# A change to a kernel

A Trainium2 kernel in raw Bass. Each change is traced through the code before it is run; then its result is given, and at the end why.

## The inputs

From the reference program:

~~~python
kernel_name = 'mk_seq_postln_d1_jaxref_r8_d81b5e'
_drawn_inputs = setup_inputs
def setup_inputs(seed: int=0):
    np.random.seed(seed)
    _w = jnp.asarray
    def _L0_attn_setup():
        import jax, jax.numpy as jnp
        import numpy as np
        D_MODEL = 128
        D_STATE = 128
        BATCH = 8
        SEQ = 512
        key = jax.random.key(seed)
        ks = jax.random.split(key, 10)
        s = 0.1
        return {'x': jax.random.normal(ks[0], (BATCH, SEQ, D_MODEL), dtype=jnp.float32), 'Wi': jax.random.normal(ks[1], (D_STATE, D_MODEL), dtype=jnp.float32) * 0.02, 'bi': jnp.zeros((D_STATE,), dtype=jnp.float32), 'Ws': jax.random.normal(ks[2], (D_STATE, D_MODEL), dtype=jnp.float32) * 0.02, 'bs': jnp.zeros((D_STATE,), dtype=jnp.float32), 'Wo': jax.random.normal(ks[3], (D_MODEL, D_STATE), dtype=jnp.float32) * 0.02, 'bo': jnp.zeros((D_MODEL,), dtype=jnp.float32), 'A': jax.random.normal(ks[4], (D_STATE, D_STATE), dtype=jnp.float32) * s, 'B': jax.random.normal(ks[5], (D_STATE, D_STATE), dtype=jnp.float32) * s, 'C': jax.random.normal(ks[6], (D_STATE, D_STATE), dtype=jnp.float32) * s}
    _L0_attn_in = _L0_attn_setup()
    def _L0_ffn_setup():
        import jax, jax.numpy as jnp
        import numpy as np
        DIM = 128
        HIDDEN = 384
        SCALE = 1.0 / 127.0
        def _dequant(w_int, dtype):
            return w_int.astype(dtype) * jnp.asarray(SCALE, dtype)
        key = jax.random.key(seed)
        k_x, k_g, k_u, k_d = jax.random.split(key, 4)
        x = jax.random.normal(k_x, (4, 256, DIM), dtype=jnp.float32)
        w_gate = jax.random.randint(k_g, (HIDDEN, DIM), -127, 128, dtype=jnp.int32)
        w_up = jax.random.randint(k_u, (HIDDEN, DIM), -127, 128, dtype=jnp.int32)
        w_down = jax.random.randint(k_d, (DIM, HIDDEN), -127, 128, dtype=jnp.int32)
        return {'x': x, 'w_gate': w_gate, 'w_up': w_up, 'w_down': w_down}
    _L0_ffn_in = _L0_ffn_setup()
    _d = {'L0_attn_x': _L0_attn_in['x'], 'L0_attn_Wi': _L0_attn_in['Wi'], 'L0_attn_bi': _L0_attn_in['bi'], 'L0_attn_Ws': _L0_attn_in['Ws'], 'L0_attn_bs': _L0_attn_in['bs'], 'L0_attn_Wo': _L0_attn_in['Wo'], 'L0_attn_bo': _L0_attn_in['bo'], 'L0_attn_A': _L0_attn_in['A'], 'L0_attn_B': _L0_attn_in['B'], 'L0_attn_C': _L0_attn_in['C'], 'L0_ffn_w_gate': _L0_ffn_in['w_gate'], 'L0_ffn_w_up': _L0_ffn_in['w_up'], 'L0_ffn_w_down': _L0_ffn_in['w_down']}
    _x0 = _d['L0_attn_x']
    _d['L0_attn_x'] = jax.random.normal(jax.random.fold_in(jax.random.key(seed), 1), (8, 512, 128), dtype=_x0.dtype)
    del _x0
    return _d
def setup_inputs(seed=0):
    import zlib
    import numpy as np
    out = dict(_drawn_inputs(seed))
    spreads = {'L0_attn_bi': (0.0, 0.1), 'L0_attn_bs': (0.0, 0.1), 'L0_attn_bo': (0.0, 0.1)}
    factors = {}
    for name, (base, spread) in spreads.items():
        noise = np.random.default_rng([zlib.crc32(name.encode()), seed]).standard_normal(out[name].shape)
        drawn = base * np.exp(spread * noise) if base else spread * noise
        out[name] = jnp.asarray(drawn.astype(out[name].dtype))
    for name, factor in factors.items():
        out[name] = (out[name] * factor).astype(out[name].dtype)
    return out
~~~

## The kernel

This version passes the check below. Parts that the changes do not touch are left out, as marked.

~~~python
import concourse.bass as bass
from concourse import mybir
from contextlib import ExitStack
BATCH, SEQ, D, HIDDEN = 8, 512, 128, 384
STEPS = 16
BLK = STEPS * BATCH
NBLK = SEQ // STEPS
HT = HIDDEN // D
EPS = 1e-5
SCALE = 1.0 / 127.0
RSQRT_MAGIC = 0x5F3759DF - 0x40000000 - 0x00400000
NEWTON = 3
X_EARLY = 8
X_CHUNKS = [(0, BLK), (BLK, 2 * BLK), (2 * BLK, 4 * BLK), (4 * BLK, X_EARLY * BLK),
            (X_EARLY * BLK, SEQ * BATCH)]
EARLY = 72
LATE = BLK - EARLY
EPS_COLUMN = (D * EPS) ** 0.5
WARM = 512
COLS = 32
HEAD = 40
def post_ln_recurrent_block(nc, x_t, w_chain, w_out, bo_row, w_gate_up, w_down, out):
    fp32, int32 = mybir.dt.float32, mybir.dt.int32
    ALU = mybir.AluOpType
    TANH = mybir.ActivationFunctionType.Tanh
    SQUARE = mybir.ActivationFunctionType.Square
    COPY = mybir.ActivationFunctionType.Copy
    ctx = ExitStack()
    with ctx:
        def sb(name, shape, dt=fp32):
            return ctx.enter_context(nc.sbuf_tensor(name, shape, dt))
        def bank(name):
            return ctx.enter_context(nc.psum_tensor(name, [128, 512], fp32))
        def sem(name):
            return ctx.enter_context(nc.semaphore(name))
        x_sb = sb("x_sb", [D, SEQ * BATCH])
        wc = sb("wc", [D, 4 * D + 2])
        A_T, B_T, Wi, Ws = (wc[:, i * D:(i + 1) * D] for i in range(4))
# ... lines 39 to 47 left out
        AWs_T, BWi_T = prev_x_T[:, 0:D], prev_x_T[:, D:2 * D]
# ... lines 49 to 54 left out
        warm = nc.const_aps.tensor(1.0, [128, 512], mybir.dt.bfloat16)
# ... lines 56 to 81 left out
        last_eps = sb("last_eps", [BLK, 1])
        raw_gate = sb("raw_gate", [D, HT, LATE])
        gate_late, both_late = sb("gate_late", [D, HT, LATE]), sb("both_late", [D, HT, LATE])
        th_late = sb("th_late", [D, HT, LATE])
        gt_early = sb("gt_early", [D, HT, EARLY])
        hid_last = sb("hid_last", [D, HT, BLK])
        pre = [bank("pre_even"), bank("pre_odd")]
        mix_bank = [bank("mix_even"), bank("mix_odd")]
        gate_ps, up_ps, down_ps = (bank(n) for n in ("gate_ps", "up_ps", "down_ps"))
        warm_ps = bank("warm_ps")
        def mix(parity):
            return mix_bank[parity][:, 0:D]
        def x1T(parity):
            return mix_bank[parity][:, D:D + BLK]
        def z(k, i, parity):
            at = i * BATCH
            if isinstance(k, int) and k == 0 and i == 0:
                return mix_bank[0][:, 0:BATCH]
            if isinstance(k, int) and k == 0 and at < HEAD:
                return pre[1][:, at:at + BATCH]
            return pre[parity][:, at:at + BATCH]
        last_sum_T = pre[0][:, 0:BLK]
        late_sum = mix_bank[0][0:LATE, 0:D + 1]
        early_mean = mix_bank[1][0:EARLY, 0:1]
        early_roots = mix_bank[1][:, D:D + EARLY]
        late_roots = mix_bank[1][:, 2 * D:2 * D + LATE]
        late_gate = pre[1][:, 0:HT * LATE]
        late_up = mix_bank[0][:, 2 * D:2 * D + HT * LATE]
        last_down = warm_ps
        bwi_loaded, aws_loaded, wo_loaded, ffn_loaded = sem("bwi_loaded"), sem("aws_loaded"), sem("wo_loaded"), sem("ffn_loaded")
        x_loaded = [sem(f"x_loaded{i}") for i in range(len(X_CHUNKS))]
        consts_ready = sem("consts_ready")
        products = sem("products")
        folded = sem("folded")
        centred = sem("centred")
        weights_ready = sem("weights_ready")
        x_blk_ready = sem("x_blk_ready")
        x_blk_used = sem("x_blk_used")
        z_ready = sem("z_ready")
        h_ready = sem("h_ready")
        mix_ready = sem("mix_ready")
        x1_ready = sem("x1_ready")
        x1T_ready, x1T_copied = sem("x1T_ready"), sem("x1T_copied")
        gate_ready, up_ready = sem("gate_ready"), sem("up_ready")
        th_ready = sem("th_ready")
        hid_ready = sem("hid_ready")
        down_ready = sem("down_ready")
        y_ready = sem("y_ready")
        y_stored = [sem("y_stored_even"), sem("y_stored_odd")]
        dve_step = sem("dve_step")
        var_ready, root_ready = sem("var_ready"), sem("root_ready")
        squares_ready = sem("squares_ready")
        early_squares_ready, early_mean_ready = sem("early_squares_ready"), sem("early_mean_ready")
        sum_T_ready, sum_T_copied = sem("sum_T_ready"), sem("sum_T_copied")
        roots_spread = sem("roots_spread")
        late_gate_ready, raw_copied, gate_scaled = sem("late_gate_ready"), sem("raw_copied"), sem("gate_scaled")
        last_eps_ready = sem("last_eps_ready")
        LAST = NBLK - 1
        block = ctx.enter_context(nc.Block())
        @block.sync
        def _(sp):
# ... lines 143 to 146 left out
            a, b = X_CHUNKS[1]
            sp.dma_start(x_sb[:, a:b], x_t[:, a:b]).then_inc(x_loaded[1], 16)
            sp.dma_start(wo[:], w_out[:, :]).then_inc(wo_loaded, 16)
            sp.dma_start(bo_sb[:], bo_row[:, :]).then_inc(wo_loaded, 16)
# ... lines 151 to 154 left out
            a, b = X_CHUNKS[2]
            sp.dma_start(x_sb[:, a:b], x_t[:, a:b]).then_inc(x_loaded[2], 16)
            sp.wait_ge(h_ready, 19)
            a, b = X_CHUNKS[3]
            sp.dma_start(x_sb[:, a:b], x_t[:, a:b]).then_inc(x_loaded[3], 16)
            def store(k, parity):
                sp.wait_ge(y_ready, k + 2)
                sp.dma_start(out[bass.ds(k * BLK, BLK), :], y[:, parity, :]).then_inc(y_stored[parity], 16)
# ... lines 163 to 166 left out
            a, b = X_CHUNKS[4]
            sp.dma_start(x_sb[:, a:b], x_t[:, a:b]).then_inc(x_loaded[4], 16)
            with nc.sync.Fori(2, NBLK // 2 - 1) as j:
                store(j * 2, 0)
# ... lines 171 to 176 left out
        def _(pool):
# ... lines 178 to 195 left out
            pool.wait_ge(consts_ready, 12)
            def copy_x(k, parity, first=False):
                if not first:
                    pool.wait_ge(x_blk_used, k - 1)
                if first and parity == 0:
                    nc.gpsimd.tensor_copy(x_blk[:, parity, BATCH:BATCH + BLK],
                                          x_sb[:, 0:BLK]).then_inc(x_blk_ready, 1)
                else:
                    nc.gpsimd.tensor_copy(x_blk[:, parity, :],
                                          x_sb[:, bass.ds(k * BLK - BATCH, BATCH + BLK)]
                                          ).then_inc(x_blk_ready, 1)
            pool.wait_ge(x_loaded[0], 16)
            copy_x(0, 0, first=True)
            pool.wait_ge(x_loaded[1], 16)
            copy_x(1, 1, first=True)
            pool.wait_ge(x_loaded[2], 16)
            copy_x(2, 0)
# ... lines 213 to 221 left out
            def power(n, rows, var):
                nc.gpsimd.tensor_tensor(root[0:rows, n:n + 1], var, minus_half[0:rows, :],
                                        ALU.pow).then_inc(root_ready, 1)
# ... lines 225 to 229 left out
            pool.wait_ge(squares_ready, 1)
            power(3, LATE, square_sum[0:LATE, 0, :])
            pool.wait_ge(var_ready, 4)
            power(4, BLK, mean_var[:, 2, 1:2])
            pool.wait_ge(squares_ready, 2)
            power(5, BLK, square_sum[:, 1, :])
        @block.scalar
        def _(act):
            a, b = X_CHUNKS[0]
            act.dma_start(wc[:, 2 * D:3 * D], w_chain[:, 2 * D:3 * D]).then_inc(bwi_loaded, 16)
            act.dma_start(wc[:, 3 * D:4 * D + 2], w_chain[:, 3 * D:4 * D + 2]).then_inc(aws_loaded, 16)
            act.dma_start(x_sb[:, a:b], x_t[:, a:b]).then_inc(x_loaded[0], 16)
            nc.scalar.preload_act_table(TANH)
            def chain_tanh(k, i, parity):
                act.wait_ge(z_ready, k * STEPS + i + 1)
                nc.scalar.activation(h[:, parity, i * BATCH:(i + 1) * BATCH],
                                     z(k, i, parity), TANH).then_inc(h_ready, 1)
            def gate_tanh(k, j):
                act.wait_ge(gate_ready, k + 1)
                nc.scalar.activation(th[:, j, :], gate_ps[:, j * BLK:(j + 1) * BLK], TANH,
                                     scale=0.5).then_inc(th_ready, 1)
            def period(k, parity, ffn=True):
                for i in range(STEPS):
                    chain_tanh(k, i, parity)
                    if ffn and 10 <= i < 10 + HT:
                        gate_tanh(k - 1, i - 10)
# ... lines 256 to 265 left out
            def square_sums(n, rows, v):
                nc.scalar.activation(squares[0:rows, n, :], v, SQUARE, scale=D ** -0.5,
                                     accum_out=square_sum[0:rows, n, :]).then_inc(squares_ready, 1)
            act.wait_ge(gate_ready, LAST + 1)
            nc.scalar.activation(th[:, :, 0:EARLY], gate_ps[:, 0:HT * BLK].rearrange(
                "p (j n) -> p j n", j=HT)[:, :, 0:EARLY], TANH, scale=0.5).then_inc(th_ready, 1)
            act.wait_ge(mix_ready, LAST + 1)
            square_sums(0, LATE, late_sum)
            act.wait_ge(late_gate_ready, 1)
            nc.scalar.activation(raw_gate[:], late_gate.rearrange("p (j n) -> p j n", j=HT),
                                 COPY).then_inc(raw_copied, 1)
            act.wait_ge(gate_scaled, 1)
            nc.scalar.activation(th_late[:, 0, :], gate_late[:, 0, :], TANH, scale=0.5).then_inc(th_ready, 1)
            act.wait_ge(gate_scaled, 2)
            nc.scalar.activation(th_late[:, 1:HT, :], gate_late[:, 1:HT, :], TANH, scale=0.5).then_inc(th_ready, 1)
            act.wait_ge(down_ready, LAST + 1)
            square_sums(1, BLK, last_down[:, 0:D + 1])
        @block.tensor
        def _(pe):
            def mm(out, lhsT, rhs, start, stop):
                for c in range(0, D, COLS):
                    last = nc.tensor.matmul(out[c:c + COLS, :], lhsT[:, c:c + COLS], rhs,
                                            start=start, stop=stop, skip_group_check=True)
                return last
            def chain_step(k, i, parity):
                at = i * BATCH
                rhs = h[:, parity, at - BATCH:at] if i else h[:, 1 - parity, BLK - BATCH:BLK]
                pe.wait_ge(h_ready, k * STEPS + i)
                mm(z(k, i, parity), A_T, rhs, start=False,
                   stop=True).then_inc(z_ready, 1)
            def pre_x(k, parity):
                pe.wait_ge(x_blk_ready, k + 1)
                mm(pre[parity][:, 0:BLK], BWi_T, x_blk[:, parity, BATCH:BATCH + BLK],
                   start=True, stop=False)
            def pre_prev_x(parity):
                mm(pre[parity][:, 0:BLK], AWs_T, x_blk[:, parity, 0:BLK], start=False, stop=False)
            def pre_bias(parity):
                mm(pre[parity][:, 0:BLK], ident[:], z_wide[:], start=False, stop=True)
            def keep_warm(columns):
                mm(warm_ps[:, 0:columns], warm[:, 0:128], warm[:, 0:columns], start=True, stop=True)
            def mm_rows(out, lhsT, rhs, rows, start, stop, first=0):
                for c in range(first, rows, COLS):
                    d = min(c + COLS, rows)
                    last = nc.tensor.matmul(out[c:d, :], lhsT[:, c:d], rhs,
                                            start=start, stop=stop, skip_group_check=True)
                return last
            def mm_halves(out, lhsT, rhs, start, stop):
                for c in range(0, D, D // 2):
                    last = nc.tensor.matmul(out[c:c + D // 2, :], lhsT[:, c:c + D // 2], rhs,
                                            start=start, stop=stop, skip_group_check=True)
                return last
            def mix_bias(parity):
                mm(mix(parity), row0[:], out_bias[:, 0:D], start=True, stop=False)
            def mix_x(parity):
                mm(mix(parity), x_blk[:, parity, BATCH:BATCH + BLK], mix_x_T[:], start=False,
                   stop=False).then_inc(x_blk_used, 1)
            def mix_h(parity):
                mm(mix(parity), h[:, parity, :], WoC_T[:], start=False,
                   stop=True).then_inc(mix_ready, 1)
            def turn_x1(k, parity):
                pe.wait_ge(x1_ready, k + 1)
                mm(x1T(parity), x1[:, parity, :], ident[:], start=True,
                   stop=True).then_inc(x1T_ready, 1)
            def gate(k, j):
                pe.wait_ge(x1T_copied, k + 1)
                last = mm(gate_ps[:, j * BLK:(j + 1) * BLK], wgu[:, j * D:(j + 1) * D], x1_T[:],
                          start=True, stop=True)
                if j == HT - 1:
                    last.then_inc(gate_ready, 1)
            def up(j):
                last = mm(up_ps[:, j * BLK:(j + 1) * BLK], wgu[:, HIDDEN + j * D:HIDDEN + (j + 1) * D],
                          x1_T[:], start=True, stop=True)
                if j == HT - 1:
                    last.then_inc(up_ready, 1)
            def residual(k):
                pe.wait_ge(y_ready, k + 1)
                mm(down_ps[:, 0:D], x1_T[:], ident[:], start=True, stop=False)
            def down(k, j):
                pe.wait_ge(hid_ready, k + 1)
                if isinstance(k, int) and k == 0 and j == 0:
                    pe.wait_ge(weights_ready, 2)
                last = mm(down_ps[:, 0:D], hid[:, j, :], wd[:, j * D:(j + 1) * D],
                          start=False, stop=(j == HT - 1))
                if j == HT - 1:
                    last.then_inc(down_ready, 1)
            def period(k, parity, down_job=True):
                for i in range(STEPS):
                    chain_step(k, i, parity)
                    if not down_job and 1 <= i < 5:
                        keep_warm(WARM)
                    if i == 0:
                        mix_h(1 - parity)
# ... lines 358 to 367 left out
                    if i == 8:
                        if not down_job:
                            pe.wait_ge(weights_ready, 1)
                        gate(k - 1, 0)
                        gate(k - 1, 1)
                    if i == 9:
                        gate(k - 1, 2)
                    if 10 <= i < 10 + HT:
                        up(i - 10)
                    if i == 13:
                        pre_bias(1 - parity)
                    if i == 14:
                        mix_bias(parity)
                    if i == 15:
                        mix_x(parity)
            for columns in (496, 496, 496, 496, 496, 288):
                keep_warm(columns)
            pe.wait_ge(bwi_loaded, 32)
            mm(gate_ps[:, 0:D], Wi, B_T, start=True, stop=True).then_inc(products, 1)
            pe.wait_ge(aws_loaded, 32)
            mm(up_ps[:, 0:D], Ws, A_T, start=True, stop=True).then_inc(products, 1)
            mm(z(0, 0, 0), B_T, bi_head[:, 0:BATCH], start=True, stop=False)
            pe.wait_ge(folded, 1)
            pe.wait_ge(x_loaded[0], 16)
            mm(z(0, 0, 0), BWi_T, x_sb[:, 0:BATCH], start=False, stop=True).then_inc(z_ready, 1)
            mm(pre[1][:, BATCH:HEAD], BWi_T, x_sb[:, BATCH:HEAD], start=True, stop=False)
            mm(pre[1][:, BATCH:HEAD], B_T, bi_head, start=False, stop=False)
            mm(pre[1][:, BATCH:HEAD], A_T, bs_head, start=False, stop=False)
            pe.wait_ge(folded, 2)
            mm(pre[1][:, BATCH:HEAD], AWs_T, x_sb[:, 0:HEAD - BATCH], start=False, stop=True)
            for i in range(1, STEPS):
                chain_step(0, i, 0)
                if i in (3, 8, 10, 13):
                    keep_warm(WARM)
                if i == 1:
                    mm(pre[0][:, HEAD:BLK], BWi_T, x_sb[:, HEAD:BLK], start=True, stop=False)
                    mm(down_ps[:, 0:1], A_T, bs_col, start=True, stop=False)
                    mm(down_ps[:, 0:1], B_T, bi_col, start=False, stop=True).then_inc(products, 1)
                if i == 2:
                    mm(pre[0][:, HEAD:BLK], AWs_T, x_sb[:, HEAD - BATCH:BLK - BATCH], start=False,
                       stop=False)
                if i == 4:
                    pe.wait_ge(folded, 3)
                    mm(pre[0][:, HEAD:BLK], ident[:], z_wide[:, HEAD:BLK], start=False, stop=True)
                if i == 5:
                    pre_x(1, 1)
                if i == 6:
                    pre_prev_x(1)
                if i == 7:
                    pre_bias(1)
                if i == 9:
                    pe.wait_ge(centred, 1)
                    mm(gate_ps[:, 0:D], C, Wo_T, start=True, stop=True).then_inc(products, 1)
                if i == 11:
                    pe.wait_ge(folded, 4)
                    mm(up_ps[:, 0:D], Ws, WoC_T[:], start=True, stop=True).then_inc(products, 1)
                if i == 12:
                    nc.tensor.matmul(down_ps[0:1, 0:D], bs_col, WoC_T[:], start=True, stop=True,
                                     skip_group_check=True).then_inc(products, 1)
                if i == 14:
                    pe.wait_ge(folded, 6)
                    mix_bias(0)
                if i == 15:
                    mix_x(0)
            period(1, 1, down_job=False)
            period(2, 0)
            with nc.tensor.Fori(1, NBLK // 2 - 1) as j:
                period(j * 2 + 1, 1)
                period(j * 2 + 2, 0)
            x_last = x_blk[:, 1, BATCH:BATCH + BLK]
            late_x = x_last[:, EARLY:BLK]
            early_h, late_h = h[:, 1, 0:EARLY], h[:, 1, EARLY:BLK]
            done = BLK - BATCH
            def early(out, weights, j, product):
                return product(out[:, j * BLK:j * BLK + EARLY], weights, x1_last[:, 0:EARLY],
                               start=True, stop=True)
            def late(out, weights, j):
                return mm_halves(out[:, j * LATE:(j + 1) * LATE], weights, x1_last[:, EARLY:BLK],
                                 start=True, stop=True)
            def spread_roots(out, n, rows, product):
                return product(out, root[:, n:n + 1].to_broadcast([BLK, D]), ident[:, 0:rows],
                               start=True, stop=True)
            gate_w = [wgu[:, j * D:(j + 1) * D] for j in range(HT)]
            up_w = [wgu[:, HIDDEN + j * D:HIDDEN + (j + 1) * D] for j in range(HT)]
            for i in range(STEPS):
                chain_step(LAST, i, 1)
# ... lines 454 to 473 left out
                if i == 10:
                    up(1)
                    mm_rows(late_sum, row0[:], out_bias[:], LATE, start=True, stop=False)
                if i == 11:
                    pe.wait_ge(early_squares_ready, 1)
                    mm_rows(early_mean, early_squares, mean_col[:], EARLY, start=True,
                            stop=True).then_inc(early_mean_ready, 1)
                    up(2)
                if i == 12:
                    mm_rows(late_sum[:, 0:D], late_x, mix_x_T[:], LATE, start=False, stop=False)
                if i == 13:
                    pe.wait_ge(root_ready, 3)
                    spread_roots(early_roots, 2, EARLY, mm).then_inc(roots_spread, 1)
                if i == 14:
                    residual(LAST - 1)
                    mm_rows(late_sum[:, 0:D], late_h, WoC_T[:], COLS, start=False, stop=True)
                if i == 15:
                    pe.wait_ge(x1T_copied, LAST + 1)
                    for j in range(HT):
                        last = early(gate_ps, gate_w[j], j, mm)
                    last.then_inc(gate_ready, 1)
                    mm(last_sum_T[:, EARLY:done], WoC_T[:], h[:, 1, EARLY:done], start=False, stop=True)
            pe.wait_ge(h_ready, SEQ)
            mm_rows(late_sum[:, 0:D], late_h, WoC_T[:], LATE, start=False, stop=True,
                    first=COLS).then_inc(mix_ready, 1)
            mm(last_sum_T[:, done:BLK], WoC_T[:], h[:, 1, done:BLK], start=False,
               stop=True).then_inc(sum_T_ready, 1)
            pe.wait_ge(hid_ready, LAST)
            for j in range(HT):
                last = early(up_ps, up_w[j], j, mm_halves)
            last.then_inc(up_ready, 1)
            pe.wait_ge(sum_T_copied, 1)
            for j in range(HT):
                last = late(late_gate, gate_w[j], j)
            last.then_inc(late_gate_ready, 1)
            pe.wait_ge(squares_ready, 1)
            for j in range(HT):
                last = late(late_up, up_w[j], j)
            last.then_inc(up_ready, 1)
            pe.wait_ge(root_ready, 4)
            spread_roots(late_roots, 3, LATE, mm_halves).then_inc(roots_spread, 1)
            pe.wait_ge(last_eps_ready, 1)
            mm_halves(last_down[:, D:D + 1], late_last, last_eps[:], start=True, stop=True)
            mm_halves(last_down[:, 0:D], x1_last, ident, start=True, stop=False)
            for j in range(HT):
                last = mm(down_ps[:, 0:D], hid[:, j, :], wd[:, j * D:(j + 1) * D],
                          start=False, stop=(j == HT - 1))
            last.then_inc(down_ready, 1)
            for j in range(HT):
                pe.wait_ge(hid_ready, LAST + 2 + min(j, 1))
                last = mm(last_down[:, 0:D], hid_last[:, j, :], wd[:, j * D:(j + 1) * D],
                          start=False, stop=(j == HT - 1))
            last.then_inc(down_ready, 1)
        @block.vector
        def _(dve):
            class Counter:
                at = 0
            def signal(ins):
                Counter.at = Counter.at + 1
                ins.then_inc(dve_step, 1)
                return Counter.at
            def scratch(n):
                return mv[:, n, 0:1], mv[:, n, 1:2], rs[:, n, 0:1], rs[:, n, 1:2], rs[:, n, 3:4]
            def root_pair(n):
                return rs[:, n, 1:3]
            def ln_stats(v, n):
                return signal(nc.vector.bn_stats(stats[:, n, :], v))
            def ln_moments(n, before):
                dve.wait_ge(dve_step, before)
                if not isinstance(before, int):
                    nc.vector.nop(nofuse=True)
                return signal(nc.vector.bn_aggr(mv[:, n, :], stats[:, n, :]))
            def ln_half(n, before):
                mean, var, nh, r, t = scratch(n)
                dve.wait_ge(dve_step, before)
                return signal(nc.vector.tensor_scalar(nh, var, EPS, -0.5, ALU.add, ALU.mult))
            def ln_guess(n, before):
                mean, var, nh, r, t = scratch(n)
                dve.wait_ge(dve_step, before)
                return signal(nc.vector.tensor_scalar(r.bitcast(int32), nh.bitcast(int32), -0.5,
                                                      float(RSQRT_MAGIC), ALU.mult, ALU.add))
            def ln_first(n, before):
                mean, var, nh, r, t = scratch(n)
                dve.wait_ge(dve_step, before)
                signal(nc.vector.scalar_tensor_tensor(out=t, in0=r, scalar=nh, in1=r,
                                                      op0=ALU.mult, op1=ALU.mult))
                return signal(nc.vector.tensor_tensor(rs[:, n, 2:3], nh, r, ALU.mult))
            def ln_square(n, before):
                mean, var, nh, r, t = scratch(n)
                dve.wait_ge(dve_step, before)
                return signal(nc.vector.tensor_tensor(t, rs[:, n, 2:3], r, ALU.mult))
            def ln_improve_pair(n, before):
                mean, var, nh, r, t = scratch(n)
                dve.wait_ge(dve_step, before)
                return signal(nc.vector.scalar_tensor_tensor(
                    out=root_pair(n), in0=t.to_broadcast([BLK, 2]), scalar=1.5, in1=root_pair(n),
                    op0=ALU.add, op1=ALU.mult))
            def ln_improve(n, before):
                mean, var, nh, r, t = scratch(n)
                dve.wait_ge(dve_step, before)
                return signal(nc.vector.scalar_tensor_tensor(out=r, in0=t, scalar=1.5, in1=r,
                                                             op0=ALU.add, op1=ALU.mult))
            def ln_out(dst, v, n, before, done):
                mean, var, nh, r, t = scratch(n)
                dve.wait_ge(dve_step, before)
                nc.vector.tensor_scalar(dst, v, mean, r, ALU.subtract, ALU.mult).then_inc(done, 1)
            def ln_root(n, at):
                at = ln_first(n, ln_guess(n, ln_half(n, ln_moments(n, at))))
                at = ln_improve_pair(n, at)
                at = ln_improve_pair(n, ln_square(n, at))
                return ln_improve(n, ln_square(n, at))
            assert NEWTON == 3
            LN_OPS = 5 + 2 * NEWTON
            def norm1(k, parity):
                dve.wait_ge(mix_ready, k + 1)
                v = mix(parity)
                ln_out(x1[:, parity, :], v, 0, ln_root(0, ln_stats(v, 0)), x1_ready)
            def copy_x1T(k, parity):
                dve.wait_ge(x1T_ready, k + 1)
                nc.vector.tensor_copy(x1_T[:], x1T(parity)).then_inc(x1T_copied, 1)
            def tiles(ps):
                return ps[:, 0:HT * BLK].rearrange("p (j n) -> p j n", j=HT)
            def gated_tiles(k):
                dve.wait_ge(th_ready, HT * (k + 1))
                return signal(nc.vector.scalar_tensor_tensor(
                    out=gt[:], in0=th[:], scalar=1.0, in1=tiles(gate_ps), op0=ALU.add, op1=ALU.mult))
            def hidden_tiles(k, gated):
                dve.wait_ge(dve_step, gated)
                dve.wait_ge(up_ready, k + 1)
                nc.vector.tensor_tensor(hid[:], gt[:], tiles(up_ps), ALU.mult).then_inc(hid_ready, 1)
            def hidden(k):
                hidden_tiles(k, gated_tiles(k))
            def norm2(k, parity, stored=None, down_ps=down_ps):
                dve.wait_ge(down_ready, k + 1)
                v = down_ps[:, 0:D]
                root = ln_root(1, ln_stats(v, 1))
                if stored is not None:
                    dve.wait_ge(y_stored[parity], stored * 16)
                ln_out(y[:, parity, :], v, 1, root, y_ready)
            dve.wait_ge(products, 1)
            nc.vector.tensor_copy(BWi_T, gate_ps[:, 0:D]).then_inc(folded, 1)
            dve.wait_ge(products, 2)
            nc.vector.tensor_copy(AWs_T, up_ps[:, 0:D]).then_inc(folded, 1)
            dve.wait_ge(products, 3)
            z_copied = signal(nc.vector.tensor_copy(z_col[:], down_ps[:, 0:1]))
            dve.wait_ge(consts_ready, 12)
            dve.wait_ge(dve_step, z_copied)
            nc.vector.tensor_scalar(z_wide[:], ones[:], z_col[:], None, ALU.mult).then_inc(folded, 1)
            dve.sem_inc(y_ready, 1)
            def column_sum(total, v):
                return signal(nc.vector.tensor_reduce(total, v, mybir.AxisListType.X, ALU.add))
            def without_mean(v, total, before):
                dve.wait_ge(dve_step, before)
                return nc.vector.scalar_tensor_tensor(out=v, in0=total.to_broadcast(list(v.shape)),
                                                      scalar=-1.0 / D, in1=v, op0=ALU.mult, op1=ALU.add)
            dve.wait_ge(wo_loaded, 32)
            at = column_sum(wo_sum[:], Wo_T)
            bo_at = column_sum(bo_sum[:], bo_sb[:])
            without_mean(Wo_T, wo_sum[:], at).then_inc(centred, 1)
            bo_centred = signal(without_mean(bo_sb[:], bo_sum[:], bo_at))
            dve.wait_ge(products, 4)
            nc.vector.tensor_copy(WoC_T[:], gate_ps[:, 0:D]).then_inc(folded, 1)
            dve.wait_ge(products, 5)
            nc.vector.scalar_tensor_tensor(out=mix_x_T[:], in0=ident[:], scalar=-1.0 / D,
                                           in1=up_ps[:, 0:D], op0=ALU.add, op1=ALU.add).then_inc(folded, 1)
            dve.wait_ge(products, 6)
            dve.wait_ge(dve_step, bo_centred)
            nc.vector.tensor_tensor(out_bias[0:1, 0:D], bo_sb[:], down_ps[0:1, 0:D],
                                    ALU.add).then_inc(folded, 1)
            dve.wait_ge(ffn_loaded, 32)
            nc.vector.tensor_scalar(wgu[:], wgu_int[:], SCALE, None, ALU.mult).then_inc(weights_ready, 1)
            wd_scaled = signal(nc.vector.tensor_scalar(wd[:], wd_int[:], SCALE, 0.5, ALU.mult, ALU.mult))
            wd_tiles = wd[:].rearrange("p (j n) -> p j n", j=HT)
            norm1(0, 0)
            copy_x1T(0, 0)
            dve.wait_ge(dve_step, wd_scaled)
            without_mean(wd_tiles, wd_sum[:], column_sum(wd_sum[:], wd_tiles)).then_inc(weights_ready, 1)
            hidden(0)
# ... lines 652 to 661 left out
            def period(k, parity, stored):
                norm1(k - 1, 1 - parity)
                copy_x1T(k - 1, 1 - parity)
                norm2(k - 2, parity, stored)
                hidden(k - 1)
# ... lines 667 to 672 left out
            def last_stats(n, rows, v):
                at = signal(nc.vector.bn_stats(stats_eps[0:rows, n, 0:6], v))
                dve.wait_ge(dve_step, at)
                nc.vector.bn_aggr(mean_var[0:rows, n, :], stats_eps[0:rows, n, :]).then_inc(var_ready, 1)
            def times_root(dst, v, n):
                dve.wait_ge(root_ready, n + 1)
                return nc.vector.tensor_tensor(dst, v, root[:, n:n + 1].to_broadcast([BLK, D]), ALU.mult)
# ... lines 680 to 682 left out
            dve.wait_ge(down_ready, LAST - 1)
            last_stats(1, BLK, down_ps[:, 0:D])
            copy_x1T(LAST - 1, 0)
            dve.wait_ge(y_stored[1], 16 * (NBLK // 2 - 2))
            nc.vector.nop(nofuse=True)
            times_root(y[:, 1, :], down_ps[:, 0:D], 1).then_inc(y_ready, 1)
            dve.wait_ge(sum_T_ready, 1)
            early_sum = signal(nc.vector.tensor_copy(sum_T[:], last_sum_T[:, 0:EARLY]))
            dve.wait_ge(dve_step, early_sum)
            nc.vector.tensor_tensor(early_squares[:], sum_T[:], sum_T[:], ALU.mult).then_inc(early_squares_ready, 1)
            dve.wait_ge(early_mean_ready, 1)
            nc.vector.tensor_scalar(early_var[:], early_mean, EPS, None, ALU.add).then_inc(var_ready, 1)
# ... lines 695 to 697 left out
            nc.vector.tensor_tensor(x1_last[:, 0:EARLY], sum_T[:], early_roots,
                                    ALU.mult).then_inc(x1T_copied, 1)
            hidden_tiles(LAST - 1, gated)
            dve.wait_ge(sum_T_ready, 2)
            nc.vector.tensor_copy(x1_last[:, EARLY:BLK], last_sum_T[:, EARLY:BLK]).then_inc(sum_T_copied, 1)
            dve.wait_ge(th_ready, HT * LAST + 1)
            gated = signal(nc.vector.scalar_tensor_tensor(
                out=gt_early[:], in0=th[:, :, 0:EARLY], scalar=1.0, in1=tiles(gate_ps)[:, :, 0:EARLY],
                op0=ALU.add, op1=ALU.mult))
            dve.wait_ge(dve_step, gated)
            dve.wait_ge(up_ready, LAST + 1)
            nc.vector.tensor_tensor(hid_last[:, :, 0:EARLY], gt_early[:], tiles(up_ps)[:, :, 0:EARLY],
                                    ALU.mult).then_inc(hid_ready, 1)
            dve.wait_ge(root_ready, 4)
            nc.vector.scalar_tensor_tensor(out=last_eps[0:LATE, :], in0=square_sum[0:LATE, 0, :],
                                           scalar=EPS_COLUMN, in1=root[0:LATE, 3:4], op0=ALU.mult,
                                           op1=ALU.mult).then_inc(last_eps_ready, 1)
            dve.wait_ge(raw_copied, 1)
            nc.vector.nop(nofuse=True)
            dve.wait_ge(up_ready, LAST + 2)
            nc.vector.nop(nofuse=True)
            dve.wait_ge(roots_spread, 2)
            late_up_tiles = late_up.rearrange("p (j n) -> p j n", j=HT)
            parts = (slice(0, 1), slice(1, HT))
            for p in parts:
                roots = late_roots.unsqueeze(1).to_broadcast([D, p.stop - p.start, LATE])
                nc.vector.tensor_tensor(gate_late[:, p, :], raw_gate[:, p, :], roots,
                                        ALU.mult).then_inc(gate_scaled, 1)
            both = []
            for n, p in enumerate(parts):
                dve.wait_ge(gate_scaled, n + 1)
                both.append(signal(nc.vector.tensor_tensor(both_late[:, p, :], gate_late[:, p, :],
                                                           late_up_tiles[:, p, :], ALU.mult)))
            for n, p in enumerate(parts):
                dve.wait_ge(dve_step, both[n])
                nc.vector.nop(nofuse=True)
                dve.wait_ge(th_ready, HT * LAST + 2 + n)
                nc.vector.scalar_tensor_tensor(out=hid_last[:, p, EARLY:BLK], in0=th_late[:, p, :], scalar=1.0,
                                               in1=both_late[:, p, :], op0=ALU.add,
                                               op1=ALU.mult).then_inc(hid_ready, 1)
            dve.wait_ge(down_ready, LAST)
            last_stats(2, BLK, down_ps[:, 0:D])
            dve.wait_ge(y_stored[0], 16 * (NBLK // 2 - 1))
            nc.vector.nop(nofuse=True)
            times_root(y[:, 0, :], down_ps[:, 0:D], 4).then_inc(y_ready, 1)
            dve.wait_ge(y_stored[1], 16 * (NBLK // 2 - 1))
            nc.vector.nop(nofuse=True)
            times_root(y[:, 1, :], last_down[:, 0:D], 5).then_inc(y_ready, 1)
def kernel(L0_attn_x, L0_attn_Wi, L0_attn_bi, L0_attn_Ws, L0_attn_bs, L0_attn_Wo, L0_attn_bo,
# ... lines 747 to 751 left out
    arrays = {
        "x_t": np.ascontiguousarray(np.transpose(L0_attn_x, (2, 1, 0))).reshape(D, SEQ * BATCH),
        "w_chain": cat([np.transpose(L0_attn_A), np.transpose(L0_attn_B), L0_attn_Wi, L0_attn_Ws,
                        np.reshape(L0_attn_bs, (D, 1)), np.reshape(L0_attn_bi, (D, 1))], axis=1),
# ... lines 756 to 762 left out
    ins = [nc.dram_tensor(n, a.shape, mybir.dt.from_np(a.dtype), kind="ExternalInput").ap()
           for n, a in arrays.items()]
    out = nc.dram_tensor("out", (SEQ * BATCH, D), mybir.dt.float32, kind="ExternalOutput").ap()
    post_ln_recurrent_block(nc, *ins, out)
    r = run_bass_kernel_spmd(nc, [arrays], core_ids=[0])
    rows = r.results[0]["out"]
    return np.ascontiguousarray(np.transpose(np.reshape(rows, (SEQ, BATCH, D)), (1, 0, 2)))
~~~

## The check

Each version is built for the chip and then run in the instruction-level simulator with its race detector on. The run must end, and the outputs must be finite and agree with the reference within bounds. A version can fail by a data race, a semaphore race, a deadlock, NaN or inf, wrong values, a read of memory that it has not written, or a refusal by the build. The simulator fills memory that was never written with NaN and refuses most reads of bytes that still belong to an earlier tile.

## Change 1, to the kernel above

~~~diff
--- before.py
+++ after.py
@@ -106,11 +106,18 @@
         early_roots = mix_bank[1][:, D:D + EARLY]
         late_roots = mix_bank[1][:, 2 * D:2 * D + LATE]
         late_gate = pre[1][:, 0:HT * LATE]
-        late_up = mix_bank[0][:, 2 * D:2 * D + HT * LATE]
+        late_up_first = pre[0][:, 2 * D:2 * D + LATE]
+        late_up = mix_bank[0][:, 2 * D:2 * D + (HT - 1) * LATE]
         last_down = warm_ps
+        def bwi_half(n):
+            return (gate_ps, down_ps)[n][:, 0:D // 2]
+        def aws_half(n):
+            return (up_ps, mix_bank[1])[n][:, 0:D // 2]
         bwi_loaded, aws_loaded, wo_loaded, ffn_loaded = sem("bwi_loaded"), sem("aws_loaded"), sem("wo_loaded"), sem("ffn_loaded")
         x_loaded = [sem(f"x_loaded{i}") for i in range(len(X_CHUNKS))]
         consts_ready = sem("consts_ready")
+        bwi_product, aws_product = sem("bwi_product"), sem("aws_product")
+        bwi_folded, aws_folded = sem("bwi_folded"), sem("aws_folded")
         products = sem("products")
         folded = sem("folded")
         centred = sem("centred")
@@ -240,6 +247,8 @@
             act.dma_start(wc[:, 3 * D:4 * D + 2], w_chain[:, 3 * D:4 * D + 2]).then_inc(aws_loaded, 16)
             act.dma_start(x_sb[:, a:b], x_t[:, a:b]).then_inc(x_loaded[0], 16)
             nc.scalar.preload_act_table(TANH)
+            act.wait_ge(aws_product, 1)
+            nc.scalar.activation(AWs_T[:, 0:D // 2], aws_half(0), COPY).then_inc(aws_folded, 1)
             def chain_tanh(k, i, parity):
                 act.wait_ge(z_ready, k * STEPS + i + 1)
                 nc.scalar.activation(h[:, parity, i * BATCH:(i + 1) * BATCH],
@@ -303,6 +312,9 @@
                 mm(pre[parity][:, 0:BLK], ident[:], z_wide[:], start=False, stop=True)
             def keep_warm(columns):
                 mm(warm_ps[:, 0:columns], warm[:, 0:128], warm[:, 0:columns], start=True, stop=True)
+            def keep_warm_whole(columns):
+                nc.tensor.matmul(warm_ps[:, 0:columns], warm[:, 0:128], warm[:, 0:columns], start=True,
+                                 stop=True, skip_group_check=True)
             def mm_rows(out, lhsT, rhs, rows, start, stop, first=0):
                 for c in range(first, rows, COLS):
                     d = min(c + COLS, rows)
@@ -380,20 +392,27 @@
                         mix_bias(parity)
                     if i == 15:
                         mix_x(parity)
-            for columns in (496, 496, 496, 496, 496, 288):
-                keep_warm(columns)
+            for _ in range(5):
+                keep_warm_whole(496)
+            keep_warm(288)
+            half = [slice(0, D // 2), slice(D // 2, D)]
             pe.wait_ge(bwi_loaded, 32)
-            mm(gate_ps[:, 0:D], Wi, B_T, start=True, stop=True).then_inc(products, 1)
+            for n in range(2):
+                mm(bwi_half(n), Wi, B_T[:, half[n]], start=True, stop=True).then_inc(bwi_product, 1)
             pe.wait_ge(aws_loaded, 32)
-            mm(up_ps[:, 0:D], Ws, A_T, start=True, stop=True).then_inc(products, 1)
+            for n in range(2):
+                mm(aws_half(n), Ws, A_T[:, half[n]], start=True, stop=True).then_inc(aws_product, 1)
             mm(z(0, 0, 0), B_T, bi_head[:, 0:BATCH], start=True, stop=False)
-            pe.wait_ge(folded, 1)
             pe.wait_ge(x_loaded[0], 16)
-            mm(z(0, 0, 0), BWi_T, x_sb[:, 0:BATCH], start=False, stop=True).then_inc(z_ready, 1)
+            for n in range(2):
+                pe.wait_ge(bwi_folded, n + 1)
+                last = mm_rows(z(0, 0, 0), BWi_T, x_sb[:, 0:BATCH], (n + 1) * D // 2, start=False, stop=True,
+                               first=n * D // 2)
+            last.then_inc(z_ready, 1)
             mm(pre[1][:, BATCH:HEAD], BWi_T, x_sb[:, BATCH:HEAD], start=True, stop=False)
             mm(pre[1][:, BATCH:HEAD], B_T, bi_head, start=False, stop=False)
             mm(pre[1][:, BATCH:HEAD], A_T, bs_head, start=False, stop=False)
-            pe.wait_ge(folded, 2)
+            pe.wait_ge(aws_folded, 2)
             mm(pre[1][:, BATCH:HEAD], AWs_T, x_sb[:, 0:HEAD - BATCH], start=False, stop=True)
             for i in range(1, STEPS):
                 chain_step(0, i, 0)
@@ -407,7 +426,7 @@
                     mm(pre[0][:, HEAD:BLK], AWs_T, x_sb[:, HEAD - BATCH:BLK - BATCH], start=False,
                        stop=False)
                 if i == 4:
-                    pe.wait_ge(folded, 3)
+                    pe.wait_ge(folded, 1)
                     mm(pre[0][:, HEAD:BLK], ident[:], z_wide[:, HEAD:BLK], start=False, stop=True)
                 if i == 5:
                     pre_x(1, 1)
@@ -419,13 +438,13 @@
                     pe.wait_ge(centred, 1)
                     mm(gate_ps[:, 0:D], C, Wo_T, start=True, stop=True).then_inc(products, 1)
                 if i == 11:
-                    pe.wait_ge(folded, 4)
+                    pe.wait_ge(folded, 2)
                     mm(up_ps[:, 0:D], Ws, WoC_T[:], start=True, stop=True).then_inc(products, 1)
                 if i == 12:
                     nc.tensor.matmul(down_ps[0:1, 0:D], bs_col, WoC_T[:], start=True, stop=True,
                                      skip_group_check=True).then_inc(products, 1)
                 if i == 14:
-                    pe.wait_ge(folded, 6)
+                    pe.wait_ge(folded, 4)
                     mix_bias(0)
                 if i == 15:
                     mix_x(0)
@@ -507,11 +526,11 @@
                 last = late(late_gate, gate_w[j], j)
             last.then_inc(late_gate_ready, 1)
             pe.wait_ge(squares_ready, 1)
-            for j in range(HT):
-                last = late(late_up, up_w[j], j)
-            last.then_inc(up_ready, 1)
+            late(late_up_first, up_w[0], 0).then_inc(up_ready, 1)
+            late(late_up, up_w[1], 0)
             pe.wait_ge(root_ready, 4)
             spread_roots(late_roots, 3, LATE, mm_halves).then_inc(roots_spread, 1)
+            late(late_up, up_w[2], 1).then_inc(up_ready, 1)
             pe.wait_ge(last_eps_ready, 1)
             mm_halves(last_down[:, D:D + 1], late_last, last_eps[:], start=True, stop=True)
             mm_halves(last_down[:, 0:D], x1_last, ident, start=True, stop=False)
@@ -610,11 +629,12 @@
                 if stored is not None:
                     dve.wait_ge(y_stored[parity], stored * 16)
                 ln_out(y[:, parity, :], v, 1, root, y_ready)
+            for n in range(2):
+                dve.wait_ge(bwi_product, n + 1)
+                nc.vector.tensor_copy(BWi_T[:, n * D // 2:(n + 1) * D // 2], bwi_half(n)).then_inc(bwi_folded, 1)
+            dve.wait_ge(aws_product, 2)
+            nc.vector.tensor_copy(AWs_T[:, D // 2:D], aws_half(1)).then_inc(aws_folded, 1)
             dve.wait_ge(products, 1)
-            nc.vector.tensor_copy(BWi_T, gate_ps[:, 0:D]).then_inc(folded, 1)
-            dve.wait_ge(products, 2)
-            nc.vector.tensor_copy(AWs_T, up_ps[:, 0:D]).then_inc(folded, 1)
-            dve.wait_ge(products, 3)
             z_copied = signal(nc.vector.tensor_copy(z_col[:], down_ps[:, 0:1]))
             dve.wait_ge(consts_ready, 12)
             dve.wait_ge(dve_step, z_copied)
@@ -631,12 +651,12 @@
             bo_at = column_sum(bo_sum[:], bo_sb[:])
             without_mean(Wo_T, wo_sum[:], at).then_inc(centred, 1)
             bo_centred = signal(without_mean(bo_sb[:], bo_sum[:], bo_at))
-            dve.wait_ge(products, 4)
+            dve.wait_ge(products, 2)
             nc.vector.tensor_copy(WoC_T[:], gate_ps[:, 0:D]).then_inc(folded, 1)
-            dve.wait_ge(products, 5)
+            dve.wait_ge(products, 3)
             nc.vector.scalar_tensor_tensor(out=mix_x_T[:], in0=ident[:], scalar=-1.0 / D,
                                            in1=up_ps[:, 0:D], op0=ALU.add, op1=ALU.add).then_inc(folded, 1)
-            dve.wait_ge(products, 6)
+            dve.wait_ge(products, 4)
             dve.wait_ge(dve_step, bo_centred)
             nc.vector.tensor_tensor(out_bias[0:1, 0:D], bo_sb[:], down_ps[0:1, 0:D],
                                     ALU.add).then_inc(folded, 1)
@@ -717,7 +737,8 @@
             dve.wait_ge(up_ready, LAST + 2)
             nc.vector.nop(nofuse=True)
             dve.wait_ge(roots_spread, 2)
-            late_up_tiles = late_up.rearrange("p (j n) -> p j n", j=HT)
+            late_ups = (late_up_first.rearrange("p (j n) -> p j n", j=1),
+                        late_up.rearrange("p (j n) -> p j n", j=HT - 1))
             parts = (slice(0, 1), slice(1, HT))
             for p in parts:
                 roots = late_roots.unsqueeze(1).to_broadcast([D, p.stop - p.start, LATE])
@@ -725,9 +746,12 @@
                                         ALU.mult).then_inc(gate_scaled, 1)
             both = []
             for n, p in enumerate(parts):
+                if n:
+                    dve.wait_ge(up_ready, LAST + 3)
+                    nc.vector.nop(nofuse=True)
                 dve.wait_ge(gate_scaled, n + 1)
                 both.append(signal(nc.vector.tensor_tensor(both_late[:, p, :], gate_late[:, p, :],
-                                                           late_up_tiles[:, p, :], ALU.mult)))
+                                                           late_ups[n], ALU.mult)))
             for n, p in enumerate(parts):
                 dve.wait_ge(dve_step, both[n])
                 nc.vector.nop(nofuse=True)
~~~

### Trace

1. Hunks in order.
 - Names: `late_up_first` = `pre[0][:, 256:312]`, `late_up` shrinks to `mix_bank[0][:, 256:368]`, `bwi_half` uses gate_ps and down_ps, `aws_half` uses up_ps and mix_bank[1], each 64 columns. Four new semaphores.
 - ACT: a COPY of `aws_half(0)` into `AWs_T[:, 0:64]` ahead of the chain.
 - PE: `keep_warm_whole`, five whole warm matmuls and one split, products in halves, z(0,0,0) in halves, waits renamed.
 - PE waits on `folded` renumbered 3→1, 4→2, 6→4.
 - PE tail: up tile 0 to `pre[0]`, tiles 1 and 2 to `mix_bank[0]`, roots in between.
 - DVE: half copies, `products` renumbered, `late_ups`, and a wait on `up_ready` for LAST + 3.

2. Warm matmuls. `nc.tensor.matmul(warm_ps[:, 0:columns], warm[:, 0:128], warm[:, 0:columns], ...)` has 496 fp32 outputs, 1984 bytes, within one 2 KiB bank. Stationary is 128 columns, moving 496. Later writes to warm_ps are by the PE too, and the Trainium skill states that matmuls complete in program order. Legal.

3. Half products. `mm(bwi_half(n), Wi, B_T[:, half[n]], ...)`: n=0 gives Wi.T @ B_T columns 0:64 in gate_ps; n=1 gives columns 64:128 in down_ps. DVE copies half n to `BWi_T[:, n*64:(n+1)*64]`, so the layout equals the old full product. The same holds for AWs: columns 0:64 from up_ps by ACT, 64:128 from mix_bank[1] by DVE. Both engines may read and write there, in fp32.

4. Can PE write a bank while another engine reads it? DVE reads gate_ps once `bwi_product` is 1; PE meanwhile writes down_ps, up_ps, mix_bank[1], then mix_bank[0]. ACT reads up_ps at `aws_product` 1 while PE writes mix_bank[1]. DVE and ACT never share a bank here: gate_ps, down_ps and mix_bank[1] against up_ps. No overlap of two engines in one bank.

5. Reuse of the four banks. down_ps is next written at i == 1 (`mm(down_ps[:, 0:1], A_T, ...)`); PE passed `pe.wait_ge(bwi_folded, 2)` before that, so DVE's read is done. gate_ps is next written at i == 9, after the same waits. up_ps (i == 11) and mix_bank[1] (`mix_bias(1)` in period 1 at the earliest in the printed lines) come after `pe.wait_ge(aws_folded, 2)`, which counts both ACT's and DVE's copies. Every reader is covered.

6. Is `aws_folded` ambiguous, being raised by two engines? Its total is 2 and the only wait is for 2, so either order of increments means both copies are done. `bwi_folded` is raised by DVE alone, whose queue is strict FIFO, so value 1 means half 0. `aws_product` 1 and 2 come from PE in order; ACT waits 1 for up_ps, DVE 2 for mix_bank[1]. Each value has one meaning.

7. z(0,0,0). `mm(z(0, 0, 0), B_T, ..., start=True)` clears and sets bits on all four quadrants of mix_bank[0]. Then mm_rows with n=0: rows=64, first=0, c = 0, 32; n=1: rows=128, first=64, c = 64, 96. Precedence `(n + 1) * D // 2` gives 64 and 128. Each piece uses `lhsT[:, c:d]`, so n=0 reads only BWi_T columns 0:64, already folded. All 128 rows accumulate once; `last.then_inc(z_ready, 1)` follows the fourth. ACT's first tanh then sees z_ready 1.

8. Deadlock at the start? ACT waits for `aws_product` 1, which PE raises after only the loads. DVE waits bwi_product 1, 2, aws_product 2, all raised before PE's first wait on DVE (`bwi_folded`, 1). PE's `aws_folded` 2 needs the ACT copy, which precedes ACT's wait on z_ready. ACT issued its DMAs before the wait, so loads start. No cycle.

9. Readers of AWs_T after the split: the head (`x_sb[:, 0:HEAD - BATCH]`) is directly after `aws_folded` 2; i == 2 and `pre_prev_x` are later on PE. The BWi_T readers after z(0,0,0) follow `bwi_folded` 2.

10. Renumbering. `products`: bias column at i == 1 → 1, C·Wo at i == 9 → 2, Ws·WoC at i == 11 → 3, bs row at i == 12 → 4. DVE waits 1, 2, 3, 4 in that order. `folded`: z_wide 1, WoC_T 2, mix_x_T 3, out_bias 4. PE waits 1 before reading z_wide, 2 before WoC_T, 4 before `mix_bias(0)`, with `mix_x(0)` after. The i == 12 write of down_ps follows the z_col read through `folded` 1. All counts match; waits on these semaphores in left-out lines cannot be checked.

11. Tail writes. `late(late_up_first, up_w[0], 0)` fills pre[0] columns 256:312 with start=True, which clears that bank's bits. Does it hurt last_sum_T in pre[0][:, 0:128]? Clearing keeps data, and its accumulation ended at `sum_T_ready` 2. Is DVE still reading it? `pe.wait_ge(sum_T_copied, 1)` precedes, and that increment is on the last printed read of last_sum_T. ACT's last chain uses pre[1] for parity 1. Ordered.

12. mix_bank[0]: `late(late_up, up_w[1], 0)` fills 256:312, `late(late_up, up_w[2], 1)` 312:368, both after `squares_ready` 1, ACT's read of late_sum. The second start=True clears bits only; tile 1 is complete and nothing adds to it. Roots go to mix_bank[1], columns 256:312, unchanged.

13. Does DVE read mix_bank[0] while PE writes tile 2 there? Up increments: LAST from the periods, LAST+1 early, LAST+2 for tile 0, LAST+3 for tile 2. The n=0 multiply reads pre[0] only, under LAST+2. For n=1, `dve.wait_ge(up_ready, LAST + 3)` stands before the mix_bank[0] read, so tiles 1 and 2 are done. The roots read is mix_bank[1], which PE no longer writes after `roots_spread` 2. The conflict is closed.

14. Shapes: late_ups[0] is [128,1,56] against `gate_late[:, 0:1, :]`; late_ups[1] is [128,2,56] against `1:3`. One PSUM input each. Weights: both_late index 0, 1, 2 gets up_w[0], up_w[1], up_w[2]. Values correct.

15. Tail progress: PE's `root_ready` 4 needs Pool's power(3) from `squares_ready` 1, then tile 2 needs nothing from DVE. `last_eps_ready` is raised before DVE's wait on LAST+3. No cycle. The four extra semaphores stay below the 256 on the core, of which some are reserved, on the printed count.

16. Weighing: nothing was found to fail. The riskiest access is DVE's multiply on mix_bank[0] beside PE's tile 2, closed by `dve.wait_ge(up_ready, LAST + 3)`; next is the two-engine copy of AWs_T, closed by `pe.wait_ge(aws_folded, 2)`. The forecast is a pass, with the left-out lines as the remaining doubt.

Verdict before the run: it passes the check (chance of passing: 90 in 100).

### Result

The version passed the check. It also gave the right result on a Trainium2 chip.

## Why change 1 passed

A near version failed with a data race:

~~~text
PsumBankConflict: PSUM bank conflict (core 0): DVE READ(mix_even) and the earlier PE WRITE(mix_even) both use PSUM bank 2, partitions 0-31, and nothing orders them: the earlier instruction is PE instruction #4314 and engine DVE is only synchronized with PE instructions through #4313.
Prior Instruction I-1660 :  PE Matmult out=[dt.float32@mix_even_set+368:[[512, 64], [1, 56]]] in=[dt.float32@x1_last_set+72:[[128, 128], [1, 56]], dt.float32@wgu_set+640:[[768, 128], [1, 64]]] start_tensor_calc=True stop_tensor_calc=True tile_size=(128, 64) tile_position=(0, 0) 
[cut]
~~~

From that version to this one:

~~~diff
--- before.py
+++ after.py
@@ -107,5 +107,6 @@
         late_roots = mix_bank[1][:, 2 * D:2 * D + LATE]
         late_gate = pre[1][:, 0:HT * LATE]
-        late_up = mix_bank[0][:, 2 * D:2 * D + HT * LATE]
+        late_up_first = pre[0][:, 2 * D:2 * D + LATE]
+        late_up = mix_bank[0][:, 2 * D:2 * D + (HT - 1) * LATE]
         last_down = warm_ps
         def bwi_half(n):
@@ -526,9 +527,9 @@
             last.then_inc(late_gate_ready, 1)
             pe.wait_ge(squares_ready, 1)
-            late(late_up, up_w[0], 0).then_inc(up_ready, 1)
-            late(late_up, up_w[1], 1)
+            late(late_up_first, up_w[0], 0).then_inc(up_ready, 1)
+            late(late_up, up_w[1], 0)
             pe.wait_ge(root_ready, 4)
             spread_roots(late_roots, 3, LATE, mm_halves).then_inc(roots_spread, 1)
-            late(late_up, up_w[2], 2).then_inc(up_ready, 1)
+            late(late_up, up_w[2], 1).then_inc(up_ready, 1)
             pe.wait_ge(last_eps_ready, 1)
             mm_halves(last_down[:, D:D + 1], late_last, last_eps[:], start=True, stop=True)
@@ -737,5 +738,6 @@
             nc.vector.nop(nofuse=True)
             dve.wait_ge(roots_spread, 2)
-            late_up_tiles = late_up.rearrange("p (j n) -> p j n", j=HT)
+            late_ups = (late_up_first.rearrange("p (j n) -> p j n", j=1),
+                        late_up.rearrange("p (j n) -> p j n", j=HT - 1))
             parts = (slice(0, 1), slice(1, HT))
             for p in parts:
@@ -750,5 +752,5 @@
                 dve.wait_ge(gate_scaled, n + 1)
                 both.append(signal(nc.vector.tensor_tensor(both_late[:, p, :], gate_late[:, p, :],
-                                                           late_up_tiles[:, p, :], ALU.mult)))
+                                                           late_ups[n], ALU.mult)))
             for n, p in enumerate(parts):
                 dve.wait_ge(dve_step, both[n])
~~~

The riskiest place is the tail. DVE starts its n=0 `both_late` multiply after `up_ready` LAST + 2 and `roots_spread` 2, while PE may still be writing the up product for tile 2, which it issues after `spread_roots`. This holds because tile 0 lies in another bank: `late_up_first = pre[0][:, 2 * D:2 * D + LATE]`, which the n=0 multiply reads as `late_ups[0]`. The n=1 multiply does read `mix_bank[0]`, but `dve.wait_ge(up_ready, LAST + 3)` puts it after tile 2.

The near version kept all three tiles in `mix_bank[0]`. Its message names a PE write at `mix_even_set+368`, which is 256 + 2·56, tile 2, by #4314, while DVE is ordered only through #4313. The DVE read is cut off; it is likely the n=0 multiply, since the n=1 multiply waits for LAST + 3. #4313 is then likely the last `spread_roots` matmul.

The rule comes from the message and agrees with the Trainium skill's PSUM page: two engines on one bank and the same 32-partition quadrant must be ordered, even at disjoint columns. pre[0] itself is free by then: `pe.wait_ge(sum_T_copied, 1)` follows the last printed DVE read of `last_sum_T`.

The trace in hindsight. The forecast was right. Step 13 decided it: it separates the n=0 multiply, which reads pre[0], from the n=1 multiply under LAST + 3. Step 13 is false at "LAST from the periods": the periods give 2 + 14·2 = 30, and `up(2)` in the last chain gives the 31st; the total LAST = 31 stands. Step 16 credits the riskiest access to the LAST + 3 wait alone; for n=0 the line that closes it is `late_up_first`, as step 13 had it. Step 11's "`sum_T_ready` 2" rests partly on a left-out increment, and step 10 leaves unseen waits open; the pass settles both for this run.

To carry over. When a consumer on another engine is let start on one part of a PSUM result while PE still writes the rest, check that the part it reads lies in a different bank (or quadrant), that its wait covers the last write into that bank, or that PE waits for its read before it writes there again; disjoint columns do not suffice.
